# A change to a kernel

A Trainium2 kernel in raw Bass. Each change is traced through the code before it is run; then its result is given, and at the end why.

## The inputs

From the reference program:

~~~python
kernel_name = 'mk_flamingo_gated_d4_seqx_r8_5b54b5'
~~~

The reference program's inputs, by name, type and shape:

~~~text
x: float32 [32, 128, 128]
ctx_2048: float32 [32, 128, 256]
itok_Bx1_68_817: int32 [32, 1]
mask_BxS2_ik0: int32 [32, 128]
mask_BxS2_if0: int32 [32, 128]
g_xattn: float32 [4]
g_ffn: float32 [4]
L0_xattn_b: float32 [128]
L0_ffn_w1_w: float32 [512, 128]
L0_ffn_w1_s: float32 [512]
L0_ffn_w2_w: float32 [512, 128]
L0_ffn_w2_s: float32 [512]
L0_ffn_h1_w: float32 [512, 512]
L0_ffn_h1_s: float32 [512]
L0_ffn_h2_w: float32 [512, 512]
L0_ffn_h2_s: float32 [512]
L0_ffn_w3_w: float32 [128, 512]
L0_ffn_w3_s: float32 [128]
L1_xattn_w_qkv: float32 [384, 128]
L1_xattn_w_proj: float32 [128, 128]
L1_xattn_b_proj: float32 [128]
L1_ffn_g1: float32 [128]
L1_ffn_g2: float32 [128]
L1_ffn_w_down: float32 [128, 64]
L1_ffn_wq: float32 [64, 64]
L1_ffn_wk: float32 [64, 64]
L1_ffn_wv: float32 [64, 64]
L1_ffn_w_up: float32 [64, 128]
L1_ffn_router_w: float32 [128, 8]
L1_ffn_w1: float32 [8, 128, 256]
L1_ffn_w2: float32 [8, 256, 128]
L1_ffn_w3: float32 [8, 128, 256]
L2_xattn_b: float32 [1]
L2_ffn_gamma: float32 [128]
L2_ffn_beta: float32 [128]
L2_ffn_Wg: float32 [8, 128]
L2_ffn_bg: float32 [8]
L2_ffn_W1: float32 [8, 512, 128]
L2_ffn_b1: float32 [8, 512]
L2_ffn_W2: float32 [8, 128, 512]
L2_ffn_b2: float32 [8, 128]
L3_xattn_W_in: float32 [128, 128]
L3_xattn_b_in: float32 [128]
L3_xattn_g_res: float32 [128]
L3_xattn_g_init: float32 [256]
L3_ffn_w_gate: float32 [512, 128]
L3_ffn_w_up: float32 [512, 128]
L3_ffn_w_down: float32 [128, 512]
~~~

## The kernel

This version passes the check below. Parts that the changes do not touch are left out, as marked.

~~~python
from contextlib import ExitStack
import numpy as np
import concourse.bass as bass
from concourse import mybir
F32 = mybir.dt.float32
BF16 = mybir.dt.bfloat16
I32 = mybir.dt.int32
ALU = mybir.AluOpType
ACT = mybir.ActivationFunctionType
AX = mybir.AxisListType
B, S, D = 32, 128, 128
NP = B // 2
NG = B // 4
LAG = 2
PVLAG = 2
EPS = 1e-5
COLS = (("L0_xattn_b", 1), ("L2_b", 1), ("w1_s", 4), ("w2_s", 4), ("h1_s", 4), ("h2_s", 4), ("w3_s", 1), ("g1", 1), ("g2", 1),
        ("gamma", 1), ("beta", 1), ("g_res", 1), ("b1", 32))
SMALL = (("w_qkvT", 128, 384), ("w_projT", 128, 128), ("w_down", 128, 64), ("wqk", 64, 128), ("wqk_sw", 64, 128), ("wv", 64, 64),
         ("w_up", 64, 128), ("router_w", 128, 8), ("WgT", 128, 8), ("W_inT", 128, 128))
CST = {}
def by_place(n, d):
    return np.arange(n * d).reshape(n, d).T.reshape(-1)
# ... lines 24 to 28 left out
    def put(name, a):
        CST[name] = (sum(p.shape[1] for p in parts), a.shape[1])
        parts.append(np.ascontiguousarray(a, f))
# ... lines 32 to 55 left out
class Queues:
    def __init__(self, nc, ctx):
        self.nc = nc
        self.names = ["pe", "dve", "act", "pool", "sp"]
        self.list = {n: [] for n in self.names}
        self.count = {n: 0 for n in self.names}
        self.sem = {n: ctx.enter_context(nc.semaphore("done_" + n)) for n in self.names}
        self.dsem = {}
        self.dcount = {}
        self.ctx = ctx
    def put(self, eng, fn, waits, inc=True):
        self.list[eng].append((fn, tuple(w for w in waits if w is not None), (self.sem[eng], 1) if inc else None))
        if inc:
            self.count[eng] += 1
        return (self.sem[eng], self.count[eng])
    def dma(self, name, out, in_, waits=(), eng="sp", **kw):
        if name not in self.dsem:
            self.dsem[name] = self.ctx.enter_context(self.nc.semaphore("dma_" + name))
            self.dcount[name] = 0
        self.dcount[name] += 16
        self.list[eng].append((lambda e: e.dma_start(out, in_, **kw), tuple(w for w in waits if w is not None),
                               (self.dsem[name], 16)))
        return (self.dsem[name], self.dcount[name])
    def emit(self, eng, handle):
        seen = {}
        for fn, waits, inc in self.list[eng]:
            for s, v in waits:
                if seen.get(s.name, 0) < v:
                    handle.wait_ge(s, v)
                    seen[s.name] = v
            ins = fn(handle)
            if ins is not None and inc is not None:
                ins.then_inc(*inc)
def build(nc, io, out, cu, stop=99):
    ctx = ExitStack()
    with ctx:
        Q = Queues(nc, ctx)
        def sb(name, shape, dt=F32):
            return ctx.enter_context(nc.sbuf_tensor(name, shape, dt))
        def dve(fn, *w, inc=True):
            return Q.put("dve", fn, w, inc)
        def act(fn, *w):
            return Q.put("act", fn, w)
        def pool(fn, *w):
            return Q.put("pool", fn, (*w, (Q.sem["pool"], Q.count["pool"])))
        def pe(fn, *w, inc=False):
            return Q.put("pe", fn, w, inc)
        PSB = [ctx.enter_context(nc.psum_tensor(f"psb{i}", [128, 512], F32)) for i in (0, 1)]
        PSD = [ctx.enter_context(nc.psum_tensor(f"psd{i}", [128, 1024], F32)) for i in (0, 1)]
        PSB += [PSD[0][:, 0:512], PSD[0][:, 512:1024], PSD[1][:, 0:512], PSD[1][:, 512:1024]]
        PSB += [ctx.enter_context(nc.psum_tensor(f"psb{i}", [128, 512], F32)) for i in (6, 7)]
        PSB = [b[:, :] for b in PSB]
# ... lines 108 to 110 left out
        def C(name):
            o, w = CST[name]
            return cst[:, o:o + w]
        X = sb("X", [128, B, D])
        U = sb("U", [128, B, D])
        WB = sb("WB", [128, 6144])
        WS = sb("WS", [128, 1216])
        Q8 = sb("Q8", [128, 3, 4096], BF16)
        K8 = sb("K8", [128, 3, 4096], BF16)
        KS = sb("KS", [128, 3, 4096], BF16)
        HB = sb("HB", [128, 8, 512])
        AT = sb("AT", [128, 2, 512])
        TT = K8[:, :, :].rearrange("p a b -> p (a b)").bitcast(F32)
# ... lines 124 to 146 left out
        VA = sb("VA", [128, 4, 2 * 144])
        VS = sb("VS", [128, 4, 2 * 144])
# ... lines 149 to 155 left out
        LG = sb("LG", [128, B, 8])
        GT = sb("GT", [128, B, 8])
        OE = sb("OE", [128, 2, 512])
        def scratch(name, n=128):
            return nc.dram_tensor(name, [NP, 6, n, 256], BF16, kind="Internal").ap()
# ... lines 161 to 167 left out
        def k_load(p):
            k_raw[p] = Q.dma(f"kin{p % 2}", sp32[:, p % 2, :], io["kT"][:, 256 * p:256 * p + 256], (sp_free[p % 2],))
        cut = (0, 4, 16, 32)
        t_x = []
        def x_load(i):
            t = Q.dma(f"x{i}", X[:, cut[i]:cut[i + 1], :], io["x"][cut[i]:cut[i + 1]].rearrange("b t d -> t b d"))
            t_x.extend([t] * (cut[i + 1] - cut[i]))
# ... lines 175 to 186 left out
        for name, n in COLS:
            col_at[name] = sum(w for nm, w in COLS[:len(col_at)])
        t_cols = Q.dma("cols", cols[:, 0:sum(w for _, w in COLS)], io["cols"])
        def col(name, i=0):
            return cols[:, col_at[name] + i:col_at[name] + i + 1]
        def row_bc(name, k, n=128):
            return io[name].rearrange("(a n) -> a n", a=1)[:, 0:n].broadcast_to([128, n])
# ... lines 194 to 206 left out
        def load_weights():
            nonlocal t_ws
            for name in wb:
                t_wb.append(Q.dma("wb", wb[name], io[name]))
            for name, _, _ in SMALL:
                t_ws = Q.dma("ws", wsm[name], io[name])
            del t_wb[:-1]
# ... lines 214 to 220 left out
        def clear(put, tile, ones):
            t = []
            for p in range(3):
                t1 = put(lambda e, p=p: e.memset(tile[0:96, p, :], 0.0))
                if ones:
                    t1 = put(lambda e, p=p: e.memset(tile[96:128, p, :], 1.0))
                t.append(t1)
            return t
# ... lines 229 to 252 left out
        def norm(src, n, waits, outs, eps=EPS, rms=False, width=128, view=lambda a: a):
# ... lines 254 to 261 left out
            if rms:
                t = pool(lambda e: e.tensor_tensor(r0, m, m, ALU.mult), t)
                t = pool(lambda e: e.tensor_tensor(r0, r0, v, ALU.add), t)
                t = pool(lambda e: e.tensor_scalar(r0, r0, eps, None, ALU.add), t)
            else:
                t = pool(lambda e: e.tensor_scalar(r0, v, eps, None, ALU.add), t)
            t = pool(lambda e: e.tensor_tensor(r1, r0, C("half")[:, 0:n].unsqueeze(2), ALU.pow), t, t_cst)
            for j in range(n):
                if rms:
                    t2 = dve(lambda e, j=j: e.tensor_scalar(outs(j), view(src[:, j, 0:width]), rs[:, k, j, 1:2], None, ALU.mult), t)
                else:
                    t2 = dve(lambda e, j=j: e.tensor_scalar(outs(j), view(src[:, j, :]), mv[:, k, j, 0:1], rs[:, k, j, 1:2],
                                                            ALU.subtract, ALU.mult), t)
# ... lines 275 to 278 left out
        def turned(k, n, bank, t, scale=None, bcol=None, dst=None, dst_free=None):
            dst = xT[:, k, 0:128 * n] if dst is None else dst
            for j in range(n):
                tp = pe(lambda e, j=j: e.transpose(PSB[bank][:, 128 * j:128 * j + 128], xn[:, k, 128 * j:128 * j + 128],
                                                   C("ident")), t, bank_free[bank], t_cst, inc=(j == n - 1))
            xn_free[k] = tp
            s = 1.0 if scale is None else scale
            bz = 0.0 if bcol is None else bcol
            f = ACT.Identity if bcol is not None else ACT.Copy
            ta = act(lambda e: e.activation(dst, PSB[bank][:, 0:128 * n], f, bias=bz, scale=s), tp, xT_free[k], dst_free, t_cols)
            bank_free[bank] = ta
            return ta
        r32_free = [None, None]
        def split(src, dst, t, free, which):
            eng = (pool, dve)[which]
            r = r32[:, which, :]
            t = eng(lambda e: e.tensor_copy(dst[:, 0, :], src), t, free)
            t = eng(lambda e: e.tensor_tensor(r, src, dst[:, 0, :], ALU.subtract), t, r32_free[which])
            t_src = t
            t = eng(lambda e: e.tensor_copy(dst[:, 1, :], r), t)
            t = eng(lambda e: e.tensor_tensor(dst[:, 2, :], r, dst[:, 1, :], ALU.subtract), t)
            r32_free[which] = t
            return t_src, t
        comp_free = [None] * 4
        comp_turn = [0]
        def split_out(src, t, dests, p, which=0):
            k = comp_turn[0] % 4
            comp_turn[0] += 1
            dst = comp[:, k, :].rearrange("p (c t) -> p c t", c=3)
            t_src, t = split(src, dst, t, comp_free[k], which)
            tds = []
            for kind, lo, n, sc in dests:
                for c, (at_, m) in enumerate(((0, 3), (3, 2), (5, 1))):
                    if kind == "q":
                        a = dst[lo:lo + n, 0:m, :]
                    else:
                        a = dst[lo:lo + n, c:c + 1, :].broadcast_to([n, m, 256])
                    td = Q.dma(f"comp{k}", sc[p, at_:at_ + m].rearrange("c p t -> p c t"), a, (t,))
            comp_free[k] = td
            return t_src, td
        def load_rows(tile, name, sc, p, dh, H, waits):
            if dh == 16:
                for par in range(2):
                    src = sc[p].rearrange("c (d h e) t -> (c d) h e t", d=8, e=2)[:, :, par, :]
                    t = Q.dma(f"{name}{p % 3}", tile[48 * par:48 * par + 48, p % 3, 0:2048].rearrange("r (h t) -> r h t", h=8), src, waits)
                return t
            return Q.dma(f"{name}{p % 3}", tile[0:6 * dh, p % 3, 0:H * 256], sc[p].rearrange("c (d h) t -> (c d) (h t)", d=dh), waits)
        def k_split(p):
            sp_free[p % 2], k_in[p] = split_out(sp32[:, p % 2, :], k_raw[p], (("k", 0, 128, sc_k),), p, 1)
            if p + 2 < NP:
                k_load(p + 2)
        x_tok = dict(enumerate(t_x))
        u_tok = {}
        q8_free = t_z[0]
        k8_free = t_z[1]
        ks_free = t_z[2]
        va_free = [t_ones] * 4
        vs_free = [t_ones] * 4
        vr_free = [None] * 3
        pt_free = [None] * 8
        mn_free = [None] * 4
        mcb_free = [None] * 2
        mres_free = [None]
        mT_free = [None] * 2
        rec_free = [None] * 2
        oe_free = [None] * 2
        side = []
        slot_no = [0]
        misc_turn = [0]
        def soon(fn, delay=2):
            side.append((slot_no[0] + delay, fn))
        def run_side(n):
            for _ in range(n):
                for i, (at_, fn) in enumerate(side):
                    if at_ <= slot_no[0]:
                        side.pop(i)
                        fn()
                        break
        def misc():
            misc_turn[0] += 1
            return 6 + misc_turn[0] % 2
        def attention(H, dh, vd, ctx_kb, self_kb, prep, finish, bias_i=None, causal=False):
            nkb = len(ctx_kb) + len(self_kb)
            tiles = [K8] * len(ctx_kb) + [KS] * len(self_kb)
            vts = [VA] * len(ctx_kb) + [VS] * len(self_kb)
            RQ = 96
            per_s = 4 // nkb
            n_s = H // per_s
            n_st = (H // 4) * nkb
            prepped = {}
            ready_m = {}
            chain = {}
            pv_wait = []
            nst = [0]
            for bk in (4, 5):
                bank_free[bk] = dve(lambda e, bk=bk: e.memset(PSB[bk], 0.0), bank_free[bk])
            def vh(vt, p, b2):
                return vt[:, p % 4, 0:2 * H * (vd + 1)].rearrange("p (b h d) -> p b h d", b=2, h=H)[:, b2]
            def head(tile, p, b2, h, rows_):
                return tile[0:rows_, p % 3, 256 * h + 128 * b2:256 * h + 128 * b2 + 128]
            def s_unit(b, i):
                p, b2 = divmod(b, 2)
                bank = i % 2
                w = [bank_free[bank], *prepped[p]["qk"]]
                extra = bias_i is not None or causal
                for hh in range(per_s):
                    h = i * per_s + hh
                    for kb in range(nkb):
                        o = PSB[bank][:, 128 * (hh * nkb + kb):128 * (hh * nkb + kb) + 128]
                        last = hh == per_s - 1 and kb == nkb - 1
                        t = pe(lambda e, o=o, h=h, kb=kb, st_=(hh == 0 and kb == 0), sp_=not extra: e.matmul(
                            o, head(Q8, p, b2, h, RQ), head(tiles[kb], p, b2, h, RQ), start=st_, stop=sp_,
                            skip_group_check=True), *w, inc=last and not extra)
                        w = []
                if bias_i is not None:
                    t = pe(lambda e: e.matmul(PSB[bank].rearrange("p (h k) -> p h k", h=4), selbb[:, b:b + 1].broadcast_to([96, 128]),
                                              biasT[:, bias_i, :].unsqueeze(1).broadcast_to([96, 4, 128]), start=False, stop=True,
                                              skip_group_check=True), t_biasT, t_cb, inc=True)
                if causal:
                    t = pe(lambda e: e.matmul(PSB[bank].rearrange("p (h k) -> p h k", h=4), identb[:, :],
                                              cnegb[:, 0, :].unsqueeze(1).broadcast_to([128, 4, 128]), start=False, stop=True,
                                              skip_group_check=True), t_cb, inc=True)
                tr = dve(lambda e: e.tensor_reduce(mneg[:, b % 4, i * per_s:(i + 1) * per_s],
                                                   PSB[bank].rearrange("p (h k) -> p h k", h=per_s), AX.X, ALU.max, negate=True),
                         t, mn_free[b % 4])
                bank_free[bank] = tr
                if i == n_s - 1:
                    k = b % 2
                    c3 = mcb[:, k, 0:3 * H].rearrange("p (c h) -> p c h", c=3)
                    mn = mneg[:, b % 4, 0:H]
                    t1 = pool(lambda e: e.tensor_copy(c3[:, 0, :], mn), tr, mcb_free[k])
                    t1 = pool(lambda e: e.tensor_tensor(mres[:, 0:H], mn, c3[:, 0, :], ALU.subtract), t1, mres_free[0])
                    mn_free[b % 4] = t1
                    t1 = pool(lambda e: e.tensor_copy(c3[:, 1, :], mres[:, 0:H]), t1)
                    t1 = pool(lambda e: e.tensor_tensor(c3[:, 2, :], mres[:, 0:H], c3[:, 1, :], ALU.subtract), t1)
                    mres_free[0] = t1
                    chain[b] = t1
                    soon(lambda: m_turn(b), 3)
            def m_turn(b):
                p, b2 = divmod(b, 2)
                k = b % 2
                mb = misc()
                o = PSB[mb].bitcast(BF16)[0:3 * H, 0:128]
                t = pe(lambda e: e.transpose(o, mcb[:, k, 0:3 * H], identb[:, :]), chain[b], t_idb, bank_free[mb], inc=True)
                mcb_free[k] = t
                t = act(lambda e: e.activation(mT[0:3 * H, k, :], o, ACT.Copy), t, mT_free[k])
                bank_free[mb] = t
                dst = Q8[96:99, p % 3, 0:H * 256].rearrange("c (h t) -> c h t", h=H)[:, :, 128 * b2:128 * b2 + 128]
                for c in range(3):
                    t2 = Q.dma(f"m{k}", dst[c:c + 1], mT[c * H:c * H + H, k, :], (t, *prepped[p]["qk"]))
                mT_free[k] = t2
                ready_m[b] = t2
            def st_unit(b, i):
                p, b2 = divmod(b, 2)
                G, kb = divmod(i, nkb)
                n = nst[0]
                nst[0] += 1
                bk = 2 + n % 2
                w = [bank_free[bk], ready_m[b]]
                for hh in range(4):
                    h = 4 * G + hh
                    o = PSB[bk][:, 128 * hh:128 * hh + 128]
                    t = pe(lambda e, o=o, h=h, hh=hh: e.matmul(o, head(tiles[kb], p, b2, h, 99), head(Q8, p, b2, h, 99),
                                                              start=(hh == 0), stop=not causal, skip_group_check=True),
                           *w, inc=(hh == 3 and not causal))
                    w = []
                if causal:
                    t = pe(lambda e: e.matmul(PSB[bk].rearrange("p (h k) -> p h k", h=4), identb[:, :],
                                              cnegb[:, 1, :].unsqueeze(1).broadcast_to([128, 4, 128]), start=False, stop=True,
                                              skip_group_check=True), t_cb, inc=True)
                bz = 0.0 if bias_i is None else bias[:, bias_i, b:b + 1]
                slot = n % 8
                te = act(lambda e: e.activation(HB[:, slot, :], PSB[bk], ACT.Exp, bias=bz), t, pt_free[slot], t_bias)
                bank_free[bk] = te
                if b2 == 1 and i == n_st - 1:
                    q8_free[p % 3] = t
                    if ctx_kb:
                        k8_free[p % 3] = t
                    if self_kb:
                        ks_free[p % 3] = t
                return (b, G, kb, slot, te)
            got = {}
            def pv_unit(u):
                b, G, kb, slot, te = u
                got.setdefault((b, G), []).append((kb, slot, te))
                if kb != nkb - 1:
                    return
                p, b2 = divmod(b, 2)
                k = b % 2
                bk = 4 + k
                blocks = got.pop((b, G))
                w = [x[2] for x in blocks] + [*prepped[p]["v"]]
                if G == 0:
                    w.append(bank_free[bk])
                for kb_, slot_, _ in blocks:
                    for hh in range(4):
                        h = 4 * G + hh
                        o = PSB[bk][32 * hh:32 * hh + vd + 1, 128 * G:128 * G + 128]
                        t = pe(lambda e, o=o, h=h, hh=hh, kb_=kb_, slot_=slot_: e.matmul(
                            o, vh(vts[kb_], p, b2)[:, h, :], HB[:, slot_, 128 * hh:128 * hh + 128],
                            start=(kb_ == 0), stop=(kb_ == nkb - 1), skip_group_check=True), *w, inc=(hh == 3))
                        w = []
                    pt_free[slot_] = t
                if G == H // 4 - 1:
                    if b2 == 1:
                        if ctx_kb:
                            va_free[p % 4] = t
                        if self_kb:
                            vs_free[p % 4] = t
                    te = act(lambda e: e.activation(OE[:, k, 0:32 * H], PSB[bk][:, 0:32 * H], ACT.Copy), t, oe_free[k])
                    bank_free[bk] = te
                    soon(lambda: pv_turn(b, te), 2)
            def pv_turn(b, te):
                k = b % 2
                mb = misc()
                for G in range(H // 4):
                    t = pe(lambda e, G=G: e.transpose(PSB[mb][:, 128 * G:128 * G + 128], OE[:, k, 128 * G:128 * G + 128], C("ident")),
                           te, bank_free[mb], inc=(G == H // 4 - 1))
                oe_free[k] = t
                o3 = PSB[mb][:, 0:32 * H].rearrange("p (h d) -> p h d", h=H)
                t = dve(lambda e: e.reciprocal(rec[:, k, 0:H], o3[:, :, vd]), t, rec_free[k])
                t = dve(lambda e: e.tensor_tensor(otmp[:, k, 0:H * vd].rearrange("p (h d) -> p h d", h=H), o3[:, :, 0:vd],
                                                  rec[:, k, 0:H].unsqueeze(2).broadcast_to([128, H, vd]), ALU.mult), t)
                bank_free[mb] = t
                finish(b, k, t)
            coming = {}
            for p in (0, 1):
                *first, last = prep(p)
                for f in first:
                    f()
                prepped[p] = last()
            for tstep in range(B + LAG):
                tasks = []
                if tstep < B:
                    tasks.append([lambda i=i: s_unit(tstep, i) for i in range(n_s)])
                if tstep >= LAG:
                    tasks.append([lambda i=i: ("st", st_unit(tstep - LAG, i)) for i in range(n_st)])
                order = sorted(((i + 0.5) / len(g), gi, f) for gi, g in enumerate(tasks) for i, f in enumerate(g))
                pp = (tstep + 4) // 2
                if tstep % 2 == 0 and pp < NP:
                    coming[pp] = prep(pp)
                    gap = max(1, 2 * (n_s + n_st) // len(coming[pp]))
                    for i in range(len(coming[pp]) - 1):
                        soon(lambda pp=pp: len(coming.get(pp, ())) > 1 and coming[pp].pop(0)(), PVLAG + i * gap)
                for _, _, f in order:
                    r = f()
                    if r is not None:
                        pv_wait.append(r[1])
                        if len(pv_wait) > PVLAG:
                            pv_unit(pv_wait.pop(0))
                    slot_no[0] += 1
                    run_side(2 if len(side) > 5 else 1)
                if tstep % 2 == 1 and (tstep + 3) // 2 in coming:
                    pp = (tstep + 3) // 2
                    for f in coming[pp][:-1]:
                        f()
                    prepped[pp] = coming.pop(pp)[-1]()
            while pv_wait:
                pv_unit(pv_wait.pop(0))
            while side:
                slot_no[0] += 8
                run_side(1)
        def load_v(p, H, dh):
            k = p % 3
            tv = Q.dma(f"vr{k}", vraw[:, k, :].rearrange("p (b d) -> p b d", b=2),
                       io["ctx_2048"][2 * p:2 * p + 2, :, 128:256].rearrange("b t d -> t b d"), (vr_free[k],))
            dst = VA[:, p % 4, 0:2 * H * (dh + 1)].rearrange("p (n d) -> p n d", d=dh + 1)
            t = pool(lambda e: e.tensor_copy(dst[:, :, 0:dh], vraw[:, k, :].rearrange("p (n d) -> p n d", d=dh)), tv, va_free[p % 4])
            vr_free[k] = t
            return t
        def heads_out(a):
            return a.rearrange("p (h d) -> p h d", h=16)
        def heads_in(a):
            return a.rearrange("p (d h) -> p h d", h=16)
        def prep_ctx(sc, dh, first):
            H = 128 // dh
            def prep(p):
                k = p % 2
                got = {}
                def query():
                    t = norm(X[:, 2 * p:2 * p + 2, :], 2, (x_tok[2 * p], x_tok[2 * p + 1], xn_free[k]),
                             lambda j: heads_in(xn[:, k, 128 * j:128 * j + 128]), view=heads_out)
                    got["n"] = t
                def query_T():
                    t = turned(k, 2, misc(), got["n"], scale=float(np.float32(dh ** -0.5)))
                    xT_free[k], got["q"] = split_out(xT[:, k, 0:256], t, (("q", 0, 128, sc),), p)
                    if first:
                        k_split(p)
                def loads():
                    tq = load_rows(Q8, "q8", sc, p, dh, H, (got["q"], q8_free[p % 3]))
                    tk = load_rows(K8, "k8", sc_k, p, dh, H, (k_in[p], k8_free[p % 3]))
                    return {"qk": [tq, tk], "v": [load_v(p, H, dh)]}
                return [query, query_T, loads]
            return prep
        def finish_add(gi):
            def finish(b, k, t):
                t = dve(lambda e: e.scalar_tensor_tensor(out=X[:, b, :], in0=otmp[:, k, :], scalar=tg[:, gi:gi + 1], in1=X[:, b, :],
                                                         op0=ALU.mult, op1=ALU.add), t, t_tg, x_tok[b])
                x_tok[b] = t
                rec_free[k] = t
            return finish
        ring = [0]
        def bank():
            ring[0] += 1
            return ring[0] % 8
        def group_T(g, src, waits, rms=False, scale=None, bcol=None, dst=None, dst_free=None):
            k = g % 2
            t = norm(src, 4, (*waits, xn_free[k]), lambda j: xn[:, k, 128 * j:128 * j + 128], rms=rms)
            return turned(k, 4, bank(), t, scale=scale, bcol=bcol, dst=dst, dst_free=dst_free)
        def xg(g):
            return [x_tok[4 * g + j] for j in range(4)]
        soon(load_weights, 12)
        attention(16, 8, 8, [0], [], prep_ctx(sc_q[0], 8, True), finish_add(0), bias_i=0)
        def y_turn(src, t, free, g):
            bt = bank()
            for j in range(4):
                t = pe(lambda e, j=j: e.transpose(PSB[bt][:, 128 * j:128 * j + 128], src[:, 128 * j:128 * j + 128], C("ident")), t,
                       bank_free[bt], inc=(j == 3))
            free[g % 2] = t
            return bt, PSB[bt].rearrange("p (b d) -> p b d", b=4), t
        def ffn0():
            t_s3 = dve(lambda e: e.tensor_scalar(col("w3_s"), col("w3_s"), tg[:, 4:5], None, ALU.mult), t_cols, t_tg)
            KF = KS[:, :, :].rearrange("p a b -> p (a b)").bitcast(F32).rearrange("p (n t) -> p n t", t=512)
            space = [(HB[:, 0:4, :], HB[:, 4:8, :]), (KF[:, 0:4, :], KF[:, 4:8, :])]
            start_w = [tuple(pt_free), tuple(t_z[2])]
            at_free = [None, None]
            hA_free, hB_free = [None, None], [None, None]
            xt, nt, hid, yt = {}, {}, {}, {}
            def n_(g):
                k = g % 2
                nt[g] = norm(X[:, 4 * g:4 * g + 4, :], 4, (*xg(g), xn_free[k]), lambda j: xn[:, k, 128 * j:128 * j + 128])
            def t_(g):
                xt[g] = turned(g % 2, 4, bank(), nt[g])
            def up(g):
                k = g % 2
                hA = space[k][0]
                hid[g] = []
                for m in range(4):
                    ba, bb = bank(), bank()
                    ta = pe(lambda e, m=m, ba=ba: e.matmul(PSB[ba], wb["w1T"][:, 128 * m:128 * m + 128], xT[:, k, :], start=True, stop=True),
                            xt[g], bank_free[ba], *t_wb, inc=True)
                    tb = pe(lambda e, m=m, bb=bb: e.matmul(PSB[bb], wb["w2T"][:, 128 * m:128 * m + 128], xT[:, k, :], start=True, stop=True),
                            bank_free[bb], inc=True)
                    a = m % 2
                    t = act(lambda e, m=m, ba=ba, a=a: e.activation(AT[:, a, :], PSB[ba], ACT.Silu, scale=col("w1_s", m)), ta, at_free[a], t_cols)
                    bank_free[ba] = t
                    t = dve(lambda e, m=m, bb=bb, a=a: e.scalar_tensor_tensor(out=hA[:, m, :], in0=PSB[bb], scalar=col("w2_s", m), in1=AT[:, a, :],
                                                                             op0=ALU.mult, op1=ALU.mult), t, tb, hA_free[k], *start_w[k])
                    bank_free[bb] = at_free[a] = t
                    hid[g].append(t)
                xT_free[k] = tb
            def mix(g, back):
                k = g % 2
                src, dst = space[k][back], space[k][1 - back]
                wname, sname = ("h1T", "h1_s") if not back else ("h2T", "h2_s")
                done, hid[g] = hid[g], []
                free = (hB_free, hA_free)[back]
                for m in range(4):
                    ba = bank()
                    for c in range(4):
                        t = pe(lambda e, m=m, c=c, ba=ba: e.matmul(
                            PSB[ba], wb[wname][:, 512 * c + 128 * m:512 * c + 128 * m + 128], src[:, c, :], start=(c == 0), stop=(c == 3)),
                            done[c], bank_free[ba], inc=(c == 3))
                    t = act(lambda e, m=m, ba=ba: e.activation(dst[:, m, :], PSB[ba], ACT.Gelu, scale=col(sname, m)),
                            t, free[k], *start_w[k])
                    bank_free[ba] = t
                    hid[g].append(t)
                tp = (Q.sem["pe"], Q.count["pe"])
                (hA_free, hB_free)[back][k] = tp
            def down(g):
                k = g % 2
                hA = space[k][0]
                by = bank()
                for c in range(4):
                    t = pe(lambda e, c=c: e.matmul(PSB[by], wb["w3T"][:, 128 * c:128 * c + 128], hA[:, c, :], start=(c == 0), stop=(c == 3)),
                           hid[g][c], bank_free[by], inc=(c == 3))
                hA_free[k] = t
                t = act(lambda e: e.activation(OE[:, k, :], PSB[by], ACT.Copy, scale=col("w3_s")), t, oe_free[k], t_s3)
                bank_free[by] = t
                yt[g] = t
            def add(g):
                bt, P4, t = y_turn(OE[:, g % 2, :], yt[g], oe_free, g)
                t = dve(lambda e: e.tensor_tensor(X[:, 4 * g:4 * g + 4, :], X[:, 4 * g:4 * g + 4, :], P4, ALU.add), t, *xg(g))
                bank_free[bt] = t
                for j in range(4):
                    x_tok[4 * g + j] = t
            n_(0)
            n_(1)
            t_(0)
            t_(1)
            up(0)
            mix(0, 0)
            for g in range(NG):
                if g + 2 < NG:
                    n_(g + 2)
                if g + 1 < NG:
                    up(g + 1)
                if g:
                    add(g - 1)
                mix(g, 1)
                if g + 2 < NG:
                    t_(g + 2)
                if g + 1 < NG:
                    mix(g + 1, 0)
                down(g)
            add(NG - 1)
            t = (Q.sem["pe"], Q.count["pe"])
            for i in range(8):
                pt_free[i] = t
            ks_free[:] = clear(lambda fn: dve(fn, t), KS, True)
        if stop >= 2:
            ffn0()
        pe_after_ffn0 = (Q.sem["pe"], Q.count["pe"])
        def v_out(bank, p, H, dh, t):
            dst = VS[:, p % 4, 0:2 * H * (dh + 1)].rearrange("p (n d) -> p n d", d=dh + 1)
            t = act(lambda e: e.activation(dst[:, :, 0:dh], PSB[bank][:, 0:2 * H * dh].rearrange("p (n d) -> p n d", d=dh), ACT.Copy),
                    t, vs_free[p % 4])
            bank_free[bank] = t
            return t
        oT_free = [None] * 2
        def prep_x1(p):
            k = p % 2
            got = {}
            def n1():
                got["n"] = norm(X[:, 2 * p:2 * p + 2, :], 2, (x_tok[2 * p], x_tok[2 * p + 1], xn_free[k]),
                                lambda j: xn[:, k, 128 * j:128 * j + 128])
            def n2():
                got["T"] = turned(k, 2, misc(), got["n"])
            def qk():
                mb = misc()
                w = wsm["w_qkvT"]
                pe(lambda e: e.matmul(PSB[mb][:, 0:256], w[:, 0:128], xT[:, k, 0:256], start=True, stop=True), got["T"], t_ws, bank_free[mb])
                t = pe(lambda e: e.matmul(PSB[mb][:, 256:512], w[:, 128:256], xT[:, k, 0:256], start=True, stop=True), inc=True)
                ta = act(lambda e: e.activation(sp32[:, 0, :], PSB[mb][:, 0:256], ACT.Copy, scale=float(np.float32(8 ** -0.5))), t, sp_free[0])
                tb = act(lambda e: e.activation(sp32[:, 1, :], PSB[mb][:, 256:512], ACT.Copy), t, sp_free[1])
                bank_free[mb] = tb
                sp_free[0], got["q"] = split_out(sp32[:, 0, :], ta, (("q", 0, 128, sc_q[1]),), p)
                sp_free[1], got["k"] = split_out(sp32[:, 1, :], tb, (("k", 0, 128, sc_s),), p, 1)
            def vv():
                mb = misc()
                for j in range(2):
                    t = pe(lambda e, j=j: e.matmul(PSB[mb][:, 128 * j:128 * j + 128], xT[:, k, 128 * j:128 * j + 128],
                                                   wsm["w_qkvT"][:, 256:384], start=True, stop=True), got["T"], bank_free[mb], inc=(j == 1))
                xT_free[k] = t
                got["v"] = v_out(mb, p, 16, 8, t)
            def loads():
                tq = load_rows(Q8, "q8", sc_q[1], p, 8, 16, (got["q"], q8_free[p % 3]))
                tk = load_rows(K8, "k8", sc_k, p, 8, 16, (k_in[p], k8_free[p % 3]))
                t2 = load_rows(KS, "ks", sc_s, p, 8, 16, (got["k"], ks_free[p % 3]))
                return {"qk": [tq, tk, t2], "v": [load_v(p, 16, 8), got["v"]]}
            return [n1, n2, qk, vv, loads]
        def finish_mm(n, wname, end):
            def finish(b, k, t):
                def turn():
                    mb = misc()
                    tp = pe(lambda e: e.transpose(PSB[mb][0:n, 0:128], otmp[:, k, 0:n], C("ident")), t, bank_free[mb], inc=True)
                    rec_free[k] = tp
                    ta = act(lambda e: e.activation(oT[0:n, k, :], PSB[mb][0:n, 0:128], ACT.Copy), tp, oT_free[k])
                    bank_free[mb] = ta
                    def mul():
                        mb = misc()
                        tm = pe(lambda e: e.matmul(PSB[mb][:, 0:128], oT[0:n, k, :], wsm[wname], start=True, stop=True), ta, t_ws,
                                bank_free[mb], inc=True)
                        oT_free[k] = tm
                        end(b, k, tm, mb)
                    soon(mul)
                soon(turn)
            return finish
        ptmp_free = [None] * 2
        def end_x1(b, k, t, mb):
            t = dve(lambda e: e.tensor_tensor(AT[:, 0, 128 * k:128 * k + 128], PSB[mb][:, 0:128], rows[:, 1, :], ALU.add), t, t_row1,
                    ptmp_free[k])
            bank_free[mb] = t
            t = dve(lambda e: e.scalar_tensor_tensor(out=X[:, b, :], in0=AT[:, 0, 128 * k:128 * k + 128], scalar=tg[:, 1:2], in1=X[:, b, :],
                                                     op0=ALU.mult, op1=ALU.add), t, x_tok[b], t_tg)
            x_tok[b] = ptmp_free[k] = t
# ... lines 755 to 757 left out
        def load_moe1(t):
            for name, at in (("m1", 0), ("m3", 2048), ("m2", 4096)):
                tt = Q.dma("wb2", WB[:, at:at + 2048], io[name], (t,))
            return tt
        def prep_f1(p):
# ... lines 763 to 766 left out
            def n1():
                t = norm(X[:, 2 * p:2 * p + 2, :], 2, (x_tok[2 * p], x_tok[2 * p + 1]), lambda j: U[:, 2 * p + j, :])
                u_tok[2 * p] = u_tok[2 * p + 1] = t
                t = norm(U[:, 2 * p:2 * p + 2, :], 2, (t, xn_free[k]), lambda j: xn[:, k, 128 * j:128 * j + 128], rms=True)
                got["T"] = turned(k, 2, misc(), t, scale=col("g1"))
            def cc():
                mb = misc()
                t = pe(lambda e: e.matmul(PSB[mb][0:64, 0:256], wsm["w_down"], xT[:, k, 0:256], start=True, stop=True), got["T"], t_ws,
                       bank_free[mb], inc=True)
                xT_free[k] = t
                got["c"] = bank_free[mb] = act(lambda e: e.activation(sp32[0:64, k, :], PSB[mb][0:64, 0:256], ACT.Copy), t, sp_free[k])
            def qk():
# ... lines 779 to 782 left out
                P = PSB[mb].rearrange("p (a b t) -> p a b t", a=2, b=2)
# ... lines 784 to 789 left out
                ptmp_free[0], got["q"] = split_out(o[0], t1, (("q", 0, 64, sc_f[0]), ("k", 64, 64, sc_f[1])), p)
            def vv():
                mb = misc()
                for j in range(2):
                    t = pe(lambda e, j=j: e.matmul(PSB[mb][:, 64 * j:64 * j + 64], sp32[0:64, k, 128 * j:128 * j + 128], wsm["wv"],
                                                   start=True, stop=True), bank_free[mb], inc=(j == 1))
                sp_free[k] = t
                got["v"] = v_out(mb, p, 16, 4, t)
            def loads():
                tq = load_rows(Q8, "q8", sc_f[0], p, 4, 16, (got["q"], q8_free[p % 3]))
                tk = load_rows(KS, "ks", sc_f[1], p, 4, 16, (got["q"], ks_free[p % 3]))
                return {"qk": [tq, tk], "v": [got["v"]]}
            return [n1, cc, qk, vv, loads]
        def end_f1(b, k, t, mb):
            t = dve(lambda e: e.tensor_tensor(U[:, b, :], PSB[mb][:, 0:128], U[:, b, :], ALU.add), t, u_tok[b])
            bank_free[mb] = u_tok[b] = t
        def set_ones(d):
            for q in range(4):
                for vt, fr in ((VA, va_free), (VS, vs_free)):
                    fr[q] = pool(lambda e, vt=vt, q=q: e.memset(vt[:, q, :], 1.0), fr[q])
        def moe_front(g, rms, wname, scale, bcol, eps_row=None, first=None):
# ... lines 811 to 817 left out
            P = PSB[ba][:, 0:32].rearrange("p (b e) -> p b e", b=4)
            L = LG[:, 4 * g:4 * g + 4, :]
            if eps_row is None:
                tl = dve(lambda e: e.tensor_copy(L, P), tp)
            else:
                tl = dve(lambda e: e.tensor_tensor(L, P, eps_row.unsqueeze(1).broadcast_to([128, 4, 8]), ALU.add), tp, t_rows2)
            bank_free[ba] = tl
            return t, tl
        small = sb("small", [128, 3, 32])
        def gates(t, plus, w):
            big = [HB[:, 4 * i:4 * i + 4, :].rearrange("p a b -> p (a b)").rearrange("p (b i j) -> p b i j", b=32, i=8) for i in range(2)]
            bc = lambda x: x.unsqueeze(2).broadcast_to([128, 32, 8])
            t = dve(lambda e: e.tensor_reduce(small[:, 0, :], LG[:, :, :], AX.X, ALU.max), t)
            t = dve(lambda e: e.tensor_tensor(LG[:, :, :], LG[:, :, :], bc(small[:, 0, :]), ALU.subtract), t)
            t = act(lambda e: e.activation(LG[:, :, :], LG[:, :, :], ACT.Exp), t)
# ... lines 833 to 858 left out
        def gate_split(t, w):
            t = dve(lambda e: e.tensor_copy(G3[:, :, 0, :], GT[:, :, :]), t, *w)
            t = dve(lambda e: e.tensor_tensor(gr[:, :, :], GT[:, :, :], G3[:, :, 0, :], ALU.subtract), t)
            t = dve(lambda e: e.tensor_copy(G3[:, :, 1, :], gr[:, :, :]), t)
            return dve(lambda e: e.tensor_tensor(G3[:, :, 2, :], gr[:, :, :], G3[:, :, 1, :], ALU.subtract), t)
        def gate_rows(g, t_gate):
            k = g % 2
            bt = bank()
            for j in range(4):
                t = pe(lambda e, j=j: e.transpose(PSB[bt].bitcast(BF16)[0:24, 128 * j:128 * j + 128],
                                                  G3[:, 4 * g + j].rearrange("p c e -> p (c e)"), identb[:, :]), t_gate, bank_free[bt], inc=(j == 3))
            gs_tok[g] = bank_free[bt] = act(lambda e: e.activation(gS[:, k, :], PSB[bt].bitcast(BF16)[0:24, 0:512], ACT.Copy), t, gS_free[k])
        def moe_back(g, ex, hid, w2, t_hid, hid_free, y_tok):
            k = g % 2
            by, bg = bank(), bank()
            n = len(hid)
            for c in range(n):
                t = pe(lambda e, c=c: e.matmul(PSB[by], w2(ex, c), hid[c], start=(c == 0), stop=(c == n - 1)), t_hid[c], bank_free[by],
# ... lines 877 to 886 left out
            YT = xT[:, k, :]
# ... lines 888 to 896 left out
        def moe_end(g, gi, t):
            b = 4 * g
            bt, P4, t = y_turn(xT[:, g % 2, :], t, yt_free, g)
            t = dve(lambda e: e.tensor_tensor(U[:, b:b + 4, :], P4, U[:, b:b + 4, :], ALU.add), t, *[u_tok[b + j] for j in range(4)])
            bank_free[bt] = t
            t = dve(lambda e: e.scalar_tensor_tensor(out=X[:, b:b + 4, :], in0=U[:, b:b + 4, :], scalar=tg[:, gi:gi + 1], in1=X[:, b:b + 4, :],
                                                     op0=ALU.mult, op1=ALU.add), t, t_tg, *xg(g))
            for j in range(4):
                x_tok[b + j] = u_tok[b + j] = t
        def moe(gi, up, nc_, w2, init, t_gate):
# ... lines 907 to 910 left out
            for n in range(8 * NG + 1):
                g, ex = divmod(n, 8)
                if n < 8 * NG:
                    cur = (g, ex, *up(g, ex))
                if end and (n % 8 == 2 or n == 8 * NG):
                    moe_end(end[0], gi, end[1])
                    end = None
                if prev:
                    pg, pex, hid, th, freed = prev
                    if pex == 0:
                        y = init(pg) if init else None
                    y = moe_back(pg, pex, hid, w2, th, freed, y)
                    if pex == 7:
                        end = (pg, y)
                if n % 8 == 4 and g + 1 < NG:
                    gate_rows(g + 1, t_gate)
                prev = cur
# ... lines 928 to 930 left out
        if stop >= 4:
# ... lines 932 to 935 left out
            for g in range(NG):
                tt, tl = moe_front(g, True, "router_w", col("g2"), None, first=k8w[g % 3] if g else k8w[0])
            t_gate = gate_split(gates(tl, None, pt_free), comp_free)
            chunk_free = [t_gate] * 8
# ... lines 940 to 957 left out
                def freed(tok):
                    for c in range(2):
                        chunk_free[(2 * ex + c) % 8] = tok
# ... lines 961 to 972 left out
        if stop >= 6:
# ... lines 974 to 979 left out
            for g in range(NG):
                t = norm(X[:, 4 * g:4 * g + 4, :], 4, xg(g), lambda j, g=g: U[:, 4 * g + j, :])
                for j in range(4):
                    u_tok[4 * g + j] = t
                tt, tl = moe_front(g, False, "WgT", col("gamma"), col("beta"), eps_row=rows2[:, :], first=t if g else k8w[0])
            t_gate = gate_split(gates(tl, 1e-8, pt_free), comp_free)
            chunk_free = [t_gate] * 8
            gT = sp32[0:8, :, :].rearrange("p a b -> p (a b)")
            gT_free = [t_gate]
            def init2(g):
                bt, by = bank(), bank()
                for j in range(4):
                    t = pe(lambda e, j=j: e.transpose(PSB[bt][0:8, 128 * j:128 * j + 128], GT[:, 4 * g + j, :], C("ident")), t_gate,
                           bank_free[bt], inc=(j == 3))
                t = act(lambda e: e.activation(gT, PSB[bt][0:8, :], ACT.Copy), t, gT_free[0])
                bank_free[bt] = t
                t = pe(lambda e: e.matmul(PSB[by], b2[:, :], gT, start=True, stop=True), t, t_b2, bank_free[by], inc=True)
                gT_free[0] = t
                t = act(lambda e: e.activation(xT[:, g % 2, :], PSB[by], ACT.Copy), t, yt_free[g % 2])
                bank_free[by] = t
                return t
# ... lines 1001 to 1013 left out
                def freed(tok):
                    for c in range(4):
                        chunk_free[(4 * ex + c) % 8] = tok
# ... lines 1017 to 1019 left out
        if stop >= 7:
# ... lines 1021 to 1033 left out
            EB = Q8[:, 0, 0:4096].rearrange("p (b t) -> p b t", b=32)
# ... lines 1035 to 1044 left out
            CX = HB[:, 0:4, :].rearrange("p a b -> p (a b)").rearrange("p (n b d) -> p n b d", n=2, b=4)
            UP, DD = HB[:, 4, :], HB[:, 5, :]
            GM, UN = HB[:, 6, :], HB[:, 7, :]
            cx_free, up_free, dd_free, gm_free, un_free = [t_pe] * 2, [t_pe], [t_pe], [t_pe], [t_pe]
            def depool(g):
# ... lines 1050 to 1061 left out
                for j in range(4):
                    t = pe(lambda e, j=j: e.matmul(PSB[b1_][:, 128 * j:128 * j + 128], bm[:, 4 * g + j:4 * g + j + 1].broadcast_to([128, 128]),
                                                   trib[:, :], start=True, stop=True), t_bm, t_cb, bank_free[b1_], inc=(j == 3))
                t = dve(lambda e: e.tensor_scalar(GM, PSB[b1_], -1.0, 0.0, ALU.add, ALU.max), t, gm_free[0])
                bank_free[b1_] = t
                t_gm = dve(lambda e: e.tensor_scalar(GM, GM, 127.0, C("iota_p"), ALU.min, ALU.is_equal), t)
# ... lines 1068 to 1086 left out
        MAGIC = 12582912.0
        if stop >= 8:
# ... lines 1089 to 1097 left out
            tp = pe(lambda e: e.matmul(PSB[b0][:, 0:3], C("ones"), ws[:, 0:3], start=True, stop=True), t, bank_free[b0], inc=True)
            t = dve(lambda e: e.tensor_scalar(ws[:, 4:7], PSB[b0][:, 0:3], 1.0 / 65536.0, 1e-5, ALU.mult, ALU.max), tp)
            bank_free[b0] = t
            t = dve(lambda e: e.reciprocal(ws[:, 8:11], ws[:, 4:7]), t)
            t_w = dve(lambda e: e.reciprocal(ws[:, 12:15], ws[:, 8:11]), t)
            for i in range(3):
                t = dve(lambda e, i=i: e.tensor_scalar(W3[:, i, :], W3[:, i, :], ws[:, 8 + i:9 + i], MAGIC, ALU.mult, ALU.add), t_w)
                t = dve(lambda e, i=i: e.tensor_scalar(W3[:, i, :], W3[:, i, :], -MAGIC, 1.0, ALU.add, ALU.min), t)
                t_wt = dve(lambda e, i=i: e.tensor_scalar(wt[:, i, :], W3[:, i, :], -1.0, None, ALU.max), t)
            qn = comp[:, 0:2, 0:512]
            qT = comp[:, 2:4, 0:512]
# ... lines 1109 to 1113 left out
            def quant(src, am, inv, dst, tmp, t, w):
                t = dve(lambda e: e.tensor_scalar(am, am, 1e-5, None, ALU.max), t)
                t = dve(lambda e: e.reciprocal(inv, am), t)
                t_s = dve(lambda e: e.tensor_scalar(am, inv, 127.0, None, ALU.mult), t)
                t = dve(lambda e: e.tensor_scalar(tmp, src, am, MAGIC, ALU.mult, ALU.add), t_s)
                t = dve(lambda e: e.tensor_scalar(dst, tmp, -MAGIC, 127.0, ALU.add, ALU.min), t, *w)
                ti = dve(lambda e: e.reciprocal(inv, am), t_s)
                return t, ti
            def ffn3_in(g):
                k = g % 2
                t = norm(X[:, 4 * g:4 * g + 4, :], 4, (*xg(g), xn_free[k], sc_free[k]), lambda j: xn[:, k, 128 * j:128 * j + 128])
                am = sc[:, k, :, 0:1]
                t = dve(lambda e: e.tensor_reduce(am, xn[:, k, :].rearrange("p (b d) -> p b d", b=4), AX.X, ALU.max,
                                                  apply_absolute_value=True), t)
                for j in range(4):
# ... lines 1129 to 1141 left out
            def ffn3_up(b, t_q, t_sc):
# ... lines 1143 to 1155 left out
                bank_free[bb] = at2[b % 2] = t
                t = dve(lambda e: e.tensor_reduce(sc[:, k, j, 4:5], HB[:, s4, :], AX.X, ALU.max, apply_absolute_value=True), t)
                t, ti = quant(HB[:, s4, :], sc[:, k, j, 4:5], sc[:, k, j, 5:6], q2[:, s4, :], HB[:, s4, :], t, (q2_free[s4],))
                h_free[s4] = t
# ... lines 1160 to 1183 left out
            for b in range(B + 2):
                if b % 4 == 2 and b // 4 + 1 < NG:
                    ins[b // 4 + 1] = ffn3_in(b // 4 + 1)
                if b < B:
                    ups[b] = ffn3_up(b, *ins[b // 4])
                if b >= 2:
                    ffn3_down(b - 2, *ups.pop(b - 2))
        t_o = Q.dma("out", out.rearrange("b t d -> t b d"), X[:, :, :], tuple(x_tok[b] for b in range(B)))
        Q.put("sp", lambda e: None, (t_o,), inc=False)
# ... lines 1193 to 1198 left out
def layout(inputs):
    n = {k: np.asarray(v) for k, v in inputs.items()}
    c = np.ascontiguousarray
    def kT(w, k):
        return c(w.T.reshape(k, 128, w.shape[0]).transpose(1, 0, 2)).reshape(128, -1)
    def per_part(v):
        return c(v.reshape(-1, 128).T)
# ... lines 1206 to 1238 left out
    a["qg"], a["qu"], a["qd"] = kT(n["L3_ffn_w_gate"], 1), kT(n["L3_ffn_w_up"], 1), kT(n["L3_ffn_w_down"], 4)
    a["cols"] = c(np.concatenate([a.pop(name) for name, _ in COLS], axis=1))
    return a
def kernel(**inputs):
    import concourse.bacc as _bacc
    from concourse.bass_utils import run_bass_kernel_spmd as _run
    nc = _bacc.Bacc("TRN2", target_bir_lowering=False, num_devices=1)
    block, cu = const_block()
    arrays = {f"in_{k}": v for k, v in {**layout(inputs), "cst": block}.items()}
    io = {k[3:]: nc.dram_tensor(k, v.shape, mybir.dt.from_np(v.dtype), kind="ExternalInput").ap() for k, v in arrays.items()}
    out = nc.dram_tensor("out", (B, S, D), F32, kind="ExternalOutput").ap()
    build(nc, io, out, cu)
    r = _run(nc, [arrays], core_ids=[0])
    return r.results[0]["out"]
~~~

## The check

Each version is built for the chip and then run in the instruction-level simulator with its race detector on. The run must end, and the outputs must be finite and agree with the reference within bounds. A version can fail by a data race, a semaphore race, a deadlock, NaN or inf, wrong values, a read of memory that it has not written, or a refusal by the build. The simulator fills memory that was never written with NaN and refuses most reads of bytes that still belong to an earlier tile.

## Change 1, to the kernel above

~~~diff
--- before.py
+++ after.py
@@ -481,6 +481,7 @@
                     pt_free[slot_] = t
                 if G == H // 4 - 1:
                     if b2 == 1:
+                        pv_done.add(p)
                         if ctx_kb:
                             va_free[p % 4] = t
                         if self_kb:
@@ -502,6 +503,13 @@
                 bank_free[mb] = t
                 finish(b, k, t)
             coming = {}
+            pv_done = set()
+            def stage(p):
+                if len(coming.get(p, ())) > 1:
+                    if coming[p][0].__name__ == "vv" and p >= 4 and p - 4 not in pv_done:
+                        soon(lambda: stage(p), 1)
+                    else:
+                        coming[p].pop(0)()
             for p in (0, 1):
                 *first, last = prep(p)
                 for f in first:
@@ -514,12 +522,12 @@
                 if tstep >= LAG:
                     tasks.append([lambda i=i: ("st", st_unit(tstep - LAG, i)) for i in range(n_st)])
                 order = sorted(((i + 0.5) / len(g), gi, f) for gi, g in enumerate(tasks) for i, f in enumerate(g))
-                pp = (tstep + 4) // 2
-                if tstep % 2 == 0 and pp < NP:
+                pp = (tstep + 5) // 2
+                if (tstep == 0 or tstep % 2 == 1) and pp < NP:
                     coming[pp] = prep(pp)
-                    gap = max(1, 2 * (n_s + n_st) // len(coming[pp]))
+                    gap = max(2, (n_s + n_st) // 4)
                     for i in range(len(coming[pp]) - 1):
-                        soon(lambda pp=pp: len(coming.get(pp, ())) > 1 and coming[pp].pop(0)(), PVLAG + i * gap)
+                        soon(lambda pp=pp: stage(pp), 1 + i * gap)
                 for _, _, f in order:
                     r = f()
                     if r is not None:
~~~

### Trace

1. Hunks in order.
 - `pv_done.add(p)` in `pv_unit` records a pair whose last PV matmuls are issued; it touches no device state.
 - `pv_done` and `stage(p)` replace the popping lambda and hold back a task named `vv`. That task writes `VS[:, p % 4]` through `v_out` in `prep_x1` and `prep_f1`.
 - `pp = (tstep + 5) // 2` is taken at step 0 and at odd steps, with a new `gap` and a delay of `1 + i * gap`. This moves the issue of xn, xT, sp32, comp, banks 6/7, VS and scratch-DRAM work. No new operand, shape or semaphore appears.

2. Which pairs are created and finished? Step 0 gives 2, step 1 gives 3, step 3 gives 4, step 13 gives 9, step 25 gives 15; step 27 gives 16, refused by `pp < NP`. Every pair 2..15 is created once. The end of an odd step finishes `(tstep + 3) // 2`: step 1 finishes 2, step 3 finishes 3, step 27 finishes 15. So pair p is created at step 2p-5 (pair 2 at step 0) and finished at the end of step 2p-3. `s_unit` needs it at step 2p, so `prepped[p]` exists.

3. Two preps now coexist in an odd step, p and p+1. Do they share buffers? `xn[:, k]`, `xT[:, k]` and, in f1, `sp32[0:64, k]` use k = p % 2, so neighbours differ. Pair p+2 is created at step 2p-1, after p was finished at 2p-3, so `xn_free[k]` and `xT_free[k]` hold p's final tokens by then. In x1, `qk` writes both halves of sp32 for every pair, but inside one call: it waits on `sp_free[0]` and `sp_free[1]`, and sets both from `split_out` before returning. Interleaving cannot fall between those lines.

4. Shared rings: `split_out` takes `comp_free[k]`, issues its DMAs and sets `comp_free[k] = td` in one call. The next use of the same `dma_comp{k}` semaphore follows a split that waited for the full earlier count, so different increments do not meet one wait. Banks 6/7 come from `misc()`, and each visible user waits on `bank_free[mb]` and replaces it before returning. The scratch tensors are indexed by p. `norm`'s own rotating scratch is partly left out; its calls remain whole calls.

5. VS is the risky buffer. Pair p overwrites slot p % 4, last read by the PV of pair p-4. That pair's last block is b = 2p-7, whose `st_unit` runs at step 2p-5; `PVLAG` = 2 puts the last `pv_unit` two units into step 2p-4. Creation now falls at 2p-5, so without a guard `vv` could take a stale `vs_free[p % 4]`. For pair 4 in x1, the delays are 1, 5, 9 and 13 of 16 slots in step 3; `vv` comes due before `pv_unit` of block 1 has finished, which is in step 4. `stage` sees `p - 4 not in pv_done` and reposts itself. When 0 enters `pv_done`, the same call sets `vs_free[0] = t`, so the next call waits on the right token.

6. Can the unguarded flush at step end bypass this? `for f in coming[pp][:-1]` runs at the end of step 2p-3, one whole step after that `pv_unit`. Closed by the step count. Pairs 0 to 3 take tokens from set-up or from the earlier phase, which drained `pv_wait` and `side`.

7. VA, Q8, K8 and KS are written by `loads`, still the last element and run only in the flush at 2p-3. Q8 slot p % 3 was last used by block 2p-5, whose `st_unit` is at step 2p-3, before the flush. `q8_free[p % 3] = t` is therefore current, and `va_free` likewise by step 5's count.

8. Does `vv` in f1 lack a wait for sp32? Its matmul names only `bank_free[mb]`. The wait on `got["c"]` must come from `qk` earlier on the PE queue, whose opening lines are left out; the order `n1, cc, qk, vv` within one list is kept, so whatever wait stood ahead of it still does.

9. Can reposting starve the side list or never end? `run_side` pops one entry and breaks, so an append inside is safe. Reposts go to the end, behind waiting work, and `run_side(2)` applies above five entries. The tight consumers are `ready_m[b]` (a KeyError if late) and the tokens set by `pv_turn` and `turn`. Phase 0: `m_turn(0)` is due at slot 6, inside step 1 (slots 5 to 8), and used at step 2; `m_turn(1)` is due at slot 10, used at step 3. In f1, with 8 slots per step, an odd step has about four turn entries and four stages, but `m_turn(b)` has nearly a whole step and sits ahead of reposts. `pv_turn(b)` precedes the OE write of b+2 by two steps. The final drain ends, because `coming.get(p, ())` is empty after the pop.

10. Python names: `pv_done` is assigned in `attention` before any `pv_unit` runs; `stage` receives p as a parameter, so its repost binds rightly. The tasks are nested defs, so `__name__` exists. `prep_ctx` has no `vv`, so no guard is needed: its VA write is in `loads`.

11. Deadlock: do any waits point forward? Every token is a count already queued when it is taken, including `k_raw[p + 2]`, which `k_split(p)` sets before pair p+2 is created. A single issue order that respects all waits exists, so the in-order sp queue cannot close a cycle.

12. Forecast: no printed line leaves an access unordered. The riskiest access is the early `v_out` write into `VS[:, p % 4]`, closed by the `pv_done` test in `stage` together with `vs_free[p % 4] = t`. What remains is the unseen body of `norm` and part of `prep_f1`. A pass is expected.

Verdict before the run: it passes the check (chance of passing: 87 in 100).

### Result

The version passed the check.

## Why change 1 passed

A near version failed with a data race:

~~~text
RaceCondition: Single-core race (core 0)
WRITE(VS) without proper synchronization with prior op READ(VS) which is PE instruction #5879, but this WRITE is only synchronized with PE instructions through #5873.
Prior Instruction I-8678 :  PE Matmult out=[dt.float32@psd1_set+896:[[1024, 5], [1, 128]]] in=[dt.float32@HB_set+3584:[[4096, 128], [1, 128]], dt.float32@VS_set+140:[[1152, 128], [1, 5]]] start_tensor_calc=True stop_tensor_calc=True tile_size=(128, 32) tile_position=(0, 0) 
[cut]
~~~

From that version to this one:

~~~diff
--- before.py
+++ after.py
@@ -482,4 +482,5 @@
                 if G == H // 4 - 1:
                     if b2 == 1:
+                        pv_done.add(p)
                         if ctx_kb:
                             va_free[p % 4] = t
@@ -503,4 +504,11 @@
                 finish(b, k, t)
             coming = {}
+            pv_done = set()
+            def stage(p):
+                if len(coming.get(p, ())) > 1:
+                    if coming[p][0].__name__ == "vv" and p >= 4 and p - 4 not in pv_done:
+                        soon(lambda: stage(p), 1)
+                    else:
+                        coming[p].pop(0)()
             for p in (0, 1):
                 *first, last = prep(p)
@@ -518,7 +526,7 @@
                 if (tstep == 0 or tstep % 2 == 1) and pp < NP:
                     coming[pp] = prep(pp)
-                    gap = max(1, 2 * (n_s + n_st) // len(coming[pp]))
+                    gap = max(2, (n_s + n_st) // 4)
                     for i in range(len(coming[pp]) - 1):
-                        soon(lambda pp=pp: len(coming.get(pp, ())) > 1 and coming[pp].pop(0)(), PVLAG + i * gap)
+                        soon(lambda pp=pp: stage(pp), 1 + i * gap)
                 for _, _, f in order:
                     r = f()
~~~

The weak place is the early V write of `prep_f1`'s and `prep_x1`'s `vv` into `VS[:, p % 4]`. Against pair p-4's PV reads it has `vs_free[p % 4]`, which is sampled when `v_out` is issued, and the token of `vv`'s own matmuls, which covers only PE work issued before them. `pv_unit` sets the `vs_free` token in the same call that runs `pv_done.add(p)`, so `stage` holds `vv` back until the token is current.

The near version has the earlier creation at odd steps but not this test. The message's reader fits f1: `VS_set+140` is slot 0, b2 = 1, head 12 at 5 columns per head, and `psd1_set+896` is bank 5, G = 3. That is the last PV group of an odd block, likely of pair 0. The writer is not named; likely it is pair 4's `v_out`.

In f1, `n_s = n_st = 4`, so the old gap is 16 // 5 = 3 and `vv` falls due at slot 2 + 9 = 11. That is just after the third item of step 2p-4, while the last `pv_unit` is popped at the fourth. In x1 the old delay is 2 + 18 = 20, and the fourth item's PV comes before the side call.

The rule comes from the code and the message: a slot's token must be taken after its last reader is issued. The original kernel created pair p at step 2p-4, which put f1's `vv` in step 2p-3.

The trace in hindsight. Step 5 decided it: the last `pv_unit` of pair p-4 falls in step 2p-4, creation falls at 2p-5, and the `pv_done` test closes the gap. Its x1 delays 1, 5, 9, 13 recount correctly; f1's are 1, 3, 5, 7, also too early without the test. Step 6's flush count holds too: 2p-3 against 2p-4.

Steps 4 and 12 left `norm`'s body open, and step 8 rested on the unseen start of f1's `qk`. The pass settles those doubts, and step 9's on late side work, for the simulator only; a chip run is not run.

To carry over. When prefetch work is issued earlier, count in issue slots, for each attention shape, whether the slot's free token is stored before the writer samples it. Here f1 missed by one item where x1 just fitted.
